# A change to a kernel

A Trainium2 kernel in raw Bass. Each change is traced through the code before it is run; then its result is given, and at the end why.

## The inputs

From the reference program:

~~~python
kernel_name = 'mk_decoder_postln_d1_seqx_r4_6a3bc6'
~~~

The reference program's inputs, by name, type and shape:

~~~text
x: float32 [64, 128, 256]
ctx_1024: float32 [64, 128, 256]
L0_attn_Wq: float32 [256, 256]
L0_attn_Wk: float32 [256, 256]
L0_attn_Wv: float32 [256, 256]
L0_attn_Wf: float32 [256, 256]
L0_attn_bf: float32 [256]
L0_attn_Wg: float32 [256, 256]
L0_attn_Wout: float32 [256, 256]
L0_attn_gamma: float32 [256]
L0_attn_beta: float32 [256]
L0_xattn_Wq: float32 [256, 256]
L0_xattn_bq: float32 [256]
L0_xattn_Wk: float32 [256, 256]
L0_xattn_bk: float32 [256]
L0_xattn_Wv: float32 [256, 256]
L0_xattn_bv: float32 [256]
L0_xattn_Wo: float32 [256, 256]
L0_xattn_bo: float32 [256]
L0_ffn_w_gate: float32 [768, 256]
L0_ffn_w_up: float32 [768, 256]
L0_ffn_w_down: float32 [256, 768]
~~~

## The kernel

This version passes the check below. Parts that the changes do not touch are left out, as marked.

~~~python
from contextlib import ExitStack
import concourse.bass as bass
from concourse import mybir
ALU = mybir.AluOpType
ACT = mybir.ActivationFunctionType
AX = mybir.AxisListType
F32 = mybir.dt.float32
F16 = mybir.dt.float16
BF16 = mybir.dt.bfloat16
I16 = mybir.dt.int16
U16 = mybir.dt.uint16
RMAX = bass.bass_isa.ReduceOp.max
P = 128
B, S, D = 64, 128, 256
H, HD = 16, 16
KC = D // P
HALF = 2
HH = H // HALF
FF = 768
FC = FF // P
# ... lines 21 to 27 left out
class Chain:
    def __init__(self, eng, sem, start=0):
        self.eng, self.sem, self.start, self.n = eng, sem, start, 0
    def did(self, ins):
        ins.then_inc(self.sem, 1)
        self.n += 1
    def wait(self):
        self.eng.wait_ge(self.sem, self.start + self.n)
    def wait_apart(self, seen):
        self.wait()
        self.eng.sem_inc(seen, 1)
def wait_if(eng, sem, value):
    if not (isinstance(value, int) and value <= 0):
        eng.wait_ge(sem, value)
def setup_block(nc, t, w):
    with ExitStack() as ctx:
        def sb(name, shape, dt=F32):
            return ctx.enter_context(nc.sbuf_tensor(name, shape, dt))
        def sem(name):
            return ctx.enter_context(nc.semaphore(name))
# ... lines 48 to 60 left out
        ones = sb("ones_row", [1, P])
        tps = [ctx.enter_context(nc.psum_tensor(f"setup_ps{i}", [P, 512], F32)) for i in range(2)]
        loaded = sem("setup_loaded")
        ident_set = sem("ident_set")
        vec = sem("setup_vec")
        quantised = sem("setup_quantised")
        turned = sem("setup_turned")
        taken = sem("setup_taken")
        row_made = sem("setup_row_made")
        NT = 16 // 4 + 2 * FC * KC // 4 + KC * FC // 4
        with nc.Block() as block:
            @block.sync
            def _(sp):
                for i, name in enumerate(XW):
                    sp.dma_start(raw[:, i], w[name].rearrange("(c p) d -> p c d", p=P)).then_inc(loaded, 16)
                sp.dma_start(rawf[:, 0], w["up"].rearrange("(c p) d -> p c d", p=P)).then_inc(loaded, 16)
                sp.dma_start(rawf[:, 1], w["gate"].rearrange("(c p) d -> p c d", p=P)).then_inc(loaded, 16)
                sp.dma_start(rawd[:], w["down"].rearrange("(c p) d -> p c d", p=P)).then_inc(loaded, 16)
# ... lines 79 to 86 stand in the diff
                for dst, src in (("gamma", "gamma"), ("beta", "beta"), ("bq", "bq"), ("bk", "bk")):
                    sp.dma_start(t[dst][:], w[src].rearrange("(c p) -> p c", p=P), allow_slow_non_contiguous=True).then_inc(loaded, 16)
                for dst in ("bv", "bo"):
                    sp.dma_start(t[dst][:], w[dst].partition_broadcast(P)).then_inc(loaded, 16)
                sp.wait_ge(loaded, 16 * 26)
            @block.gpsimd
            def _(pool):
                nc.gpsimd.memset(t["ident"][:], 0.0).then_inc(ident_set, 1)
                pool.wait_ge(ident_set, 1)
                nc.gpsimd.affine_select(out=t["ident"][:], in_=t["ident"][:], compare_op=ALU.not_equal, fill=1.0,
                                        base=0, pattern=[[-1, P]], channel_multiplier=1).then_inc(ident_set, 1)
            @block.vector
            def _(dve):
                V = nc.vector
                c = Chain(dve, vec)
                dve.wait_ge(ident_set, 2)
                dve.wait_ge(loaded, 16 * 26)
                ident = t["ident"]
# ... lines 105 to 111 stand in the diff
                c.did(V.tensor_reduce(t["pick"][:], ident.rearrange("p (g h) -> p h g", h=H), AX.X, ALU.add))
                c.wait()
                c.did(V.tensor_copy(t["pick_b"][:], t["pick"][:].unsqueeze(2).to_broadcast([P, H, P])))
                c.did(V.tensor_scalar(t["bq"][:], t["bq"][:], 1.0 / HD ** 0.5, None, ALU.mult))
                c.did(V.tensor_scalar(t["gamma"][:], t["gamma"][:], 0.5, None, ALU.mult))
                c.did(V.tensor_scalar(t["beta"][:], t["beta"][:], 0.5, None, ALU.mult))
                for s in range(2):
                    c.did(V.memset(t["v1"][:, s, :, :, HD], 1.0))
                for raw_, s_, r_, ci, nch in ((rawf, su, ru, cu, 2 * FC), (rawd, sd, rd, cd, KC)):
                    flat = raw_.rearrange("p a c d -> p (a c d)") if raw_ is rawf else raw_.rearrange("p c d -> p (c d)")
# ... lines 122 to 124 left out
                    c.wait()
                    c.did(V.tensor_scalar(s_[:], s_[:], 1.0 / 7.0, TINY, ALU.mult, ALU.max))
                    c.wait()
# ... lines 128 to 130 left out
                    c.wait()
                    c.did(V.reciprocal(ci[:], top[:]))
                    c.did(V.tensor_tensor(blocks, blocks, r_[:].unsqueeze(2).to_broadcast([P, nb, QBLOCK]), ALU.mult))
                    c.wait()
# ... lines 135 to 137 left out
                    c.wait()
                    c.did(V.tensor_tensor(blocks, blocks, s_[:].unsqueeze(2).to_broadcast([P, nb, QBLOCK]), ALU.mult))
                    c.wait()
                dve.sem_inc(quantised, 1)
                n = 0
                def bank():
                    nonlocal n
                    n += 1
                    dve.wait_ge(turned, n)
                    return tps[(n - 1) % 2]
                for i in range(4):
                    src = bank()
                    V.tensor_copy(t["w_x"][:, i].rearrange("p k o -> p (k o)"), src[:]).then_inc(taken, 1)
                for hi, lo in ([(t["w_uh"], t["w_ul"])] * (2 * FC * KC // 4) + [(t["w_dh"], t["w_dl"])] * (KC * FC // 4)):
                    src = bank()
# ... lines 153 to 155 left out
                    c.wait()
                    V.tensor_tensor(l_, src[:], h_, ALU.subtract).then_inc(taken, 1)
                dve.wait_ge(row_made, 1)
                c.did(V.tensor_copy(cdt[:], tps[0][0:1, 0:D]))
                c.wait()
                dve.sem_inc(quantised, 1)
# ... lines 162 to 164 left out
            def _(pe):
                T = nc.tensor
                ident = t["ident"]
# ... lines 168 to 179 left out
                up = [rawf[:, a, c_, kc * P:(kc + 1) * P] for kc in range(KC) for a in range(2) for c_ in range(FC)]
                for g in range(len(up) // 4):
                    four(up[4 * g:4 * g + 4])
                dn = [rawd[:, oc, c_ * P:(c_ + 1) * P] for c_ in range(FC) for oc in range(KC)]
                for g in range(len(dn) // 4):
                    four(dn[4 * g:4 * g + 4])
                pe.wait_ge(taken, NT)
                for oc in range(KC):
                    m = T.transpose(tps[0][0:1, oc * P:(oc + 1) * P], cdm[:, oc:oc + 1], ident[:])
                m.then_inc(row_made, 1)
# ... lines 190 to 406 stand in the diff
    NV, NG = 4, 2
    with ExitStack() as ctx:
        def sb(name, shape, dt=F32):
            return ctx.enter_context(nc.sbuf_tensor(name, shape, dt))
        def sem(name):
            return ctx.enter_context(nc.semaphore(name))
        def bank(name):
            return ctx.enter_context(nc.psum_tensor(name, [P, 512], F32))
        xs = sb("att_x", [P, 2, 2, D])
        cs = sb("att_ctx", [P, 2, 2, D])
        os_ = sb("att_o", [P, 2, 2, D])
        xT = sb("att_xT", [P, KC, 2 * P])
# ... lines 419 to 428 left out
        kT = sb("att_kT", [P, 2, KC, 2 * P])
        qT = sb("att_qT", [P, KC, 2 * P])
        qm = sb("att_qm", [P, 2, KC, 2, HH, P])
# ... lines 432 to 452 left out
        a_loaded = [sem(f"a_loaded{i}") for i in range(2)]
# ... lines 454 to 457 left out
        q = {n: sem(n) for n in names}
        def steps(eng, step):
            step(0, 0, 0, True, False)
            with eng.Fori(0, (NP - 2) // 2) as j:
                for u in range(2):
                    step(2 * j + 1 + u, (1 + u) % 2, j + u, True, True)
            step(NP - 1, 1, (NP - 2) // 2, True, True)
            step(NP, 0, NP // 2, False, True)
        def has_next(p, front):
            return front and not (isinstance(p, int) and p == NP - 1)
        with nc.Block() as block:
            @block.sync
            def _(sp):
                def load(pair, slot):
                    rows = bass.ds(2 * pair, 2)
                    for dst, src in ((xs, x_d), (cs, ctx_d), (os_, o_d)):
                        sp.dma_start(dst[:, slot], src[rows].rearrange("b t d -> t b d")).then_inc(a_loaded[slot], 16)
# ... lines 475 to 481 left out
            def _(pe):
                T = nc.tensor
                ident = t["ident"]
# ... lines 485 to 492 left out
                def across(bank_, wt, rhs, done):
                    for oc in range(KC):
                        for kc in range(KC):
                            m = T.matmul(bank_[:, oc * 2 * P:(oc + 1) * 2 * P], wt[:, kc, oc * P:(oc + 1) * P],
                                         rhs[:, kc], start=(kc == 0), stop=(kc == KC - 1))
                    m.then_inc(done, 1)
# ... lines 499 to 504 left out
                def scores(n, s, b):
                    for g in range(4):
                        pe.wait_ge(q["s_taken"], 4 * n + g + 1)
                        for m_ in range(4):
                            h = 4 * g + m_
                            m = T.matmul(SB[g % 2][:, m_ * P:(m_ + 1) * P], qm[:, s, h // HH, b, h % HH],
                                         kT[:, s, h // HH, b * P:(b + 1) * P], start=True, stop=True)
                        m.then_inc(q["s_made"], 1)
# ... lines 513 to 548 left out
                def step(p, s, before, front, attn):
                    n0, so = 2 * p - 2, 1 - s
# ... lines 551 to 604 left out
                act.sem_inc(q["e_ready"], CR)
# ... lines 606 to 794 left out
def feedforward_block(nc, t, g_d, u_d, out_d):
    TOK = 512
# ... lines 797 to 800 left out
    W = HC * TOK
    I_MULT = 65536.0
    with ExitStack() as ctx:
        def sb(name, shape, dt=F32):
            return ctx.enter_context(nc.sbuf_tensor(name, shape, dt))
        def sem(name):
            return ctx.enter_context(nc.semaphore(name))
# ... lines 808 to 819 left out
        banks = [ctx.enter_context(nc.psum_tensor(f"ff_bank{i}", [P, 512], F32)) for i in range(6)]
# ... lines 821 to 842 left out
                    dve.sem_inc(q["part"], 1)
# ... lines 844 to 850 left out
                        V.tensor_scalar(xi[:, s], t["x2"][:, bass.ds(n * BT, BT), :].rearrange("p b d -> p (b d)"),
                                        one(R_X), None, ALU.mult).then_inc(q["whole"], 1)
# ... lines 853 to 881 left out
                    dve.sem_inc(q["part"], 1)
# ... lines 883 to 894 left out
                def _(pool):
                    pool.wait_ge(q["part"], 1)
                    nc.gpsimd.partition_all_reduce(topa[:, 0:1], top1[:, 0:1], P, RMAX).then_inc(q["all"], 1)
                    pool.wait_ge(q["part"], 2)
                    nc.gpsimd.partition_all_reduce(topa[:], top1[:], P, RMAX).then_inc(q["all"], 1)
# ... lines 900 to 934 left out
                    def keep(n):
                        for part in range(2):
                            act.wait_ge(q["turned"], 4 + 2 * n + part + 1)
                            A.activation(xq[:, bass.ds(n, 1), part].rearrange("p a k n -> p (a k n)"),
                                         turnb[part][:], ACT.Copy).then_inc(q["kept"], 1)
# ... lines 940 to 947 left out
        def middle_sweep(name, a, scratch, pre):
            with ExitStack() as c2:
                def sb2(nm, shape, dt=F32):
                    return c2.enter_context(nc.sbuf_tensor(name + nm, shape, dt))
# ... lines 952 to 961 left out
                    def _(pe):
                        with pe.Fori(0, NT) as n:
                            tile = xq[:, bass.ds(n, 1)].rearrange("p a h k n -> p (a h) k n")
                            for c in range(FC):
                                pe.wait_ge(q["rounded"], n * FC + c + 1)
                                chunk_products(nc.tensor, banks[c], a, c, tile, q["made"])
# ... lines 968 to 1000 left out
                                pool.sem_inc(q["seen"], 1)
# ... lines 1002 to 1029 left out
                        dve.sem_inc(q["part"], 1)
# ... lines 1031 to 1059 left out
                        def load(n, s):
                            sp.dma_start(src[:, s], part(scratch[0], n, s)).then_inc(loaded[s], 16)
                        def store(n, s):
                            sp.wait_ge(q["prod"], 2 + 2 * n + s + 1)
                            sp.dma_start(part(scratch[1], n, s), ob[:, s]).then_inc(stored[s], 16)
# ... lines 1065 to 1081 left out
        with ExitStack() as c4:
            def sb4(nm, shape, dt=F32):
                return c4.enter_context(nc.sbuf_tensor("s4_" + nm, shape, dt))
# ... lines 1085 to 1100 left out
            with nc.Block() as block:
# ... lines 1102 to 1105 left out
                    def load(n, s):
                        sp.dma_start(pin[:, s], u_d[bass.ds(n, 1)].rearrange("a p n -> (a p) n")).then_inc(loaded[s], 16)
                    def store(n, s):
                        sp.wait_ge(q["outs"], BT + BT * (n + 1))
                        sp.dma_start(out_d[bass.ds(n * BT, BT)].rearrange("b t d -> t b d"), ob[:, s]).then_inc(stored[s], 16)
# ... lines 1111 to 1125 left out
                def _(act):
                    A = nc.scalar
# ... lines 1128 to 1133 left out
                    def normed(n, s, before):
                        act.wait_ge(stored[s], 16 * (before + 1))
                        act.wait_ge(q["shift"], n + 1)
                        for b in range(BT):
                            A.activation(ob[:, s, b], y[:, s, b * D:(b + 1) * D], ACT.Identity, bias=nb[:, s, b:b + 1],
                                         scale=rs[:, s, b:b + 1]).then_inc(q["outs"], 1)
# ... lines 1140 to 1148 left out
                def _(pe):
                    T = nc.tensor
                    pe.sem_inc(q["made"], 4)
                    with pe.Fori(0, NT // 2) as j:
                        for u in range(2):
                            n = 2 * j + u
                            pe.wait_ge(q["low"], 4 + 2 * n + 2)
                            for b in range(BT):
                                bank_ = banks[2 * u + b // 2][:, b % 2 * D:(b % 2 + 1) * D]
# ... lines 1158 to 1160 left out
                                for c in range(FC):
                                    at = slice(c * TOK + b * S, c * TOK + (b + 1) * S)
# ... lines 1163 to 1169 left out
                def _(pool):
                    G = nc.gpsimd
                    def add(n, s):
                        pool.wait_ge(q["scaled"], 4 + 2 * n + 2)
                        G.tensor_tensor(y[:, s], y[:, s], t["x2"][:, bass.ds(n * BT, BT), :].rearrange("p b d -> p (b d)"),
                                        ALU.add).then_inc(q["added"], 1)
# ... lines 1176 to 1183 left out
                def _(dve):
# ... lines 1185 to 1195 left out
                    def scaled(n, s):
                        wait_if(dve, q["outs"], BT * n)
                        for i in range(2):
                            dve.wait_ge(q["made"], 4 + 2 * n + i + 1)
                            V.tensor_tensor(y[:, s, i * 2 * D:(i + 1) * 2 * D].rearrange("p (b d) -> p b d", b=2),
                                            banks[2 * s + i].rearrange("p (b d) -> p b d", b=2),
                                            t["top_d"][:].unsqueeze(1).to_broadcast([P, 2, D]), ALU.mult).then_inc(q["scaled"], 1)
                    def stats(n, s):
                        c = Chain(dve, q["chain"], n * PER)
                        dve.wait_ge(q["added"], n + 1)
# ... lines 1206 to 1210 left out
                        c.wait()
                        assert c.n == PER
                        V.tensor_scalar(mv[:, s, :, 1], mv[:, s, :, 1], EPS, None, ALU.add).then_inc(q["var"], 1)
                    def shift(n, s):
                        dve.wait_ge(q["rstd"], n + 1)
                        V.scalar_tensor_tensor(nb[:, s], mv[:, s, :, 0], -1.0, rs[:, s], ALU.mult,
                                               ALU.mult).then_inc(q["shift"], 1)
                    def step(n, s, before, first=False, ahead=True):
                        scaled(n, s)
                        if ahead:
                            rounded(n + 2, s, before + 1)
                        stats(n, s)
                        if ahead:
                            low(n + 2, s)
                        shift(n, s)
# ... lines 1226 to 1234 left out
def decoder_layer(nc, x_d, ctx_d, w, out_d):
    with ExitStack() as ctx:
        def sb(name, shape, dt=F32):
            return ctx.enter_context(nc.sbuf_tensor(name, shape, dt))
        NT = B * S // 512
        stats_seen = ctx.enter_context(nc.semaphore("stats_seen"))
        o_d = nc.dram_tensor("rec_scratch", (B, S, D), F32).ap()
        g_d = nc.dram_tensor("gate_scratch", (NT, P, FC * 512), F32).ap()
        u_d = nc.dram_tensor("product_scratch", (NT, P, FC * 512), F32).ap()
        t = {
            "ident": sb("ident", [P, P]), "ident_b": sb("ident_b", [P, P], BF16), "ident_h": sb("ident_h", [P, P], F16),
            "half_pow": sb("half_pow", [P, 4]), "stats_seen": stats_seen,
            "w_uh": sb("w_uh", [P, KC * 2 * FC * P], F16), "w_ul": sb("w_ul", [P, KC * 2 * FC * P], F16),
            "w_dh": sb("w_dh", [P, FC * D], F16), "w_dl": sb("w_dl", [P, FC * D], F16),
            "top_u": sb("top_u", [P, 2 * FC]), "top_d": sb("top_d", [P, D]),
            "x2": sb("x2", [P, B, D]), "x2_top": sb("x2_top", [P, B]),
        }
        with ExitStack() as early:
            def se(name, shape, dt=F32):
# ... lines 1254 to 1261 stand in the diff
                "gamma": se("gamma", [P, KC]), "beta": se("beta", [P, KC]),
                "bq": se("bq", [P, KC]), "bk": se("bk", [P, KC]),
                "bv": se("bv", [P, D]), "bo": se("bo", [P, D]),
                "v1": se("v1", [P, 2, 2, H, HD + 1]),
            })
            setup_block(nc, t, w)
            recurrence_block(nc, t, x_d, o_d)
            attention_block(nc, t, x_d, ctx_d, o_d)
        feedforward_block(nc, t, g_d, u_d, out_d)
# ... lines 1271 to 1291 left out
~~~

## The check

Each version is built for the chip and then run in the instruction-level simulator with its race detector on. The run must end, and the outputs must be finite and agree with the reference within bounds. A version can fail by a data race, a semaphore race, a deadlock, NaN or inf, wrong values, a read of memory that it has not written, or a refusal by the build. The simulator fills memory that was never written with NaN and refuses most reads of bytes that still belong to an earlier tile.

## Change 1, to the kernel above

~~~diff
--- before.py
+++ after.py
@@ -79,8 +79,7 @@
                 for kc in range(KC):
                     rows = slice(kc * P, (kc + 1) * P)
                     for i, name in enumerate(["q", "k", "v", "f"]):
-                        sp.dma_start(t["w_rec"][:, kc, :, i, :],
-                                     w[name][rows].rearrange("p (h c) -> p h c", h=HALF)).then_inc(loaded, 16)
+                        sp.dma_start(t["w_rec"][:, kc, i, :], w[name][rows]).then_inc(loaded, 16)
                     sp.dma_start(t["w_g"][:, kc, :], w["g"][rows]).then_inc(loaded, 16)
                     sp.dma_start(t["w_out"][:, kc, :], w["out"][rows]).then_inc(loaded, 16)
                 sp.dma_start(t["bf_row"][:], w["bf"].rearrange("(a d) -> a d", a=1)).then_inc(loaded, 16)
@@ -105,7 +104,6 @@
                 c.did(V.tensor_copy(t["ident_b"][:], ident[:]))
                 c.did(V.tensor_copy(t["ident_h"][:], ident[:]))
                 c.did(V.memset(ones[:], 1.0))
-                c.did(V.memset(t["ones64"][:], 1.0))
                 c.did(V.memset(t["half_pow"][:], -0.5))
                 c.did(V.tensor_reduce(t["own"][:], ident.rearrange("p (v d) -> p v d", v=HH), AX.X, ALU.add))
                 c.did(V.memset(t["mparts"][:], 0.0))
@@ -190,217 +188,363 @@
                 pe.wait_ge(quantised, 2)
                 T.matmul(tps[1][:, 0:D], ones[:], cdt[:], start=True, stop=True).then_inc(row_made, 1)
 def recurrence_block(nc, t, x_d, o_d):
-    T = 8
-    NB = S // T
-    XS = 4
-    R = 4
-    KV_POOL = (5,)
-    KV_VECTOR = [h for h in range(HH) if h not in KV_POOL]
-    NPJ = 4
-    IJ = HD * HD
-    KEPT = HH - 1
+    NP = B // 2
+    NC = 4
+    CH = P // NC
+    NR = 4
+    SUB = CH // NR
+    FLOOR = -18.0
+    NE = 3 + NR
+    EXPS = NR + NE - 1
+    TAKES = 7
     with ExitStack() as ctx:
         def sb(name, shape, dt=F32):
             return ctx.enter_context(nc.sbuf_tensor(name, shape, dt))
         def sem(name):
             return ctx.enter_context(nc.semaphore(name))
-        xin = sb("rec_x", [P, XS, D])
-        xT = sb("rec_xT", [P, 2, KC, P])
-        qkv = sb("rec_qkv", [P, 2, T, 3, P])
-        gate = sb("rec_gate", [P, 2, T + 1, P])
-        last = sb("rec_last", [P, IJ * (T + 1)])
-        spread = sb("rec_spread", [P, 2, IJ * (T + 1)])
-        outb = sb("rec_out", [P, 2, T, P])
-        tp = [ctx.enter_context(nc.psum_tensor(f"rec_tp{i}", [P, 512], F32)) for i in range(2)]
-        pj = [ctx.enter_context(nc.psum_tensor(f"rec_pj{i}", [P, 512], F32)) for i in range(NPJ)]
-        x_loaded = [sem(f"x_loaded{i}") for i in range(XS)]
-        x_turned = sem("x_turned")
-        xT_ready = sem("xT_ready")
-        projected = sem("projected")
-        qkvg_ready = sem("qkvg_ready")
-        kv_v = sem("kv_v")
-        kv_g = sem("kv_g")
-        scanned = sem("scanned")
-        gates_spread = sem("gates_spread")
-        carried = sem("carried")
-        sq_made = sem("sq_made")
-        summed = sem("summed")
-        stored = [sem(f"stored{i}") for i in range(2)]
-        zeroed = sem("rec_zeroed")
-        CR = 2
-        o_view = o_d.rearrange("b t (h c) -> h b t c", h=HALF)
-        x2_flat = t["x2"].rearrange("p b d -> p (b d)")
-        def states_row(h):
-            return x2_flat[:, h * IJ * (T + 1):(h + 1) * IJ * (T + 1)] if h < KEPT else last[:]
-        def states(h):
-            return states_row(h).rearrange("p (i j t) -> p i j t", i=HD, j=HD)
-        def over(ap, h, axis, n):
-            ap = ap[:, :, h * HD:(h + 1) * HD].rearrange("p t c -> p c t")
-            return ap.unsqueeze(axis).to_broadcast([P, HD, HD, n])
-        def product_kv(eng, engine, i, slot, h, done):
-            eng.wait_ge(summed, HH * i + h + 1)
-            eng.wait_ge(carried, HH * i + h + 1)
-            eng.wait_ge(qkvg_ready, 2 * (NPJ + T * i + T))
-            engine.tensor_tensor(states(h)[:, :, :, 1:], over(qkv[:, slot, :, 2], h, 2, T), over(qkv[:, slot, :, 1], h, 1, T),
-                                 ALU.mult).then_inc(done, 1)
+        def bank(name):
+            return ctx.enter_context(nc.psum_tensor(name, [P, 512], F32))
+        until = sb("rec_until", [P, P])
+        marks = sb("rec_marks", [P, NR + 3, P])
+        sums_of = sb("rec_sums_of", [P, NE, P], F16)
+        parity = sb("rec_parity", [P, 2])
+        eights = sb("rec_eights", [P, P // SUB])
+        sixteens = sb("rec_sixteens", [P, HH])
+        hidden = sb("rec_hidden", [P, NR])
+        ones_row = sb("rec_ones_row", [1, P])
+        ones_col = sb("rec_ones_col", [P, 1])
+        xs = sb("rec_x", [P, 2, 2, D])
+        xT = sb("rec_xT", [P, KC, 2 * P])
+        kT = sb("rec_kT", [P, 2, KC, 2 * P])
+        qm = sb("rec_qm", [P, 2, KC, 2, 2 * P])
+        v = sb("rec_v", [P, 2, 2 * D])
+        zc = sb("rec_z", [P, 2 * D])
+        ez = sb("rec_ez", [P, 2 * D])
+        nl = sb("rec_nl", [P, 2 * D])
+        nh = sb("rec_nh", [P, 2 * D], F16)
+        nlo = sb("rec_nlo", [P, 2 * D], F16)
+        spare = t["x2"].rearrange("p b d -> p (b d)")
+        cut = [0, 2 * (EXPS - NR) * 2 * D, 2 * EXPS * 2 * D, 2 * EXPS * 2 * D + 2 * H * P]
+        e = spare[:, cut[0]:cut[1]].rearrange("p (s k n) -> p s k n", s=2, k=EXPS - NR)
+        um = spare[:, cut[1]:cut[2]].rearrange("p (s r n) -> p s r n", s=2, r=NR)
+        mt = spare[:, cut[2]:cut[3]].rearrange("p (b h n) -> p b h n", b=2, h=H)
+        wa = sb("rec_wa", [P, 2, 2 * D])
+        tmp = sb("rec_tmp", [P, 2 * H, NR + 2, HD])
+        o = sb("rec_o", [P, 2, 2 * D])
+        F = [bank("rec_f0"), bank("rec_f1")]
+        E = [bank("rec_e0"), bank("rec_e1")]
+        M = [bank("rec_m0"), bank("rec_m1")]
+        O = [bank("rec_o0"), bank("rec_o1")]
+        loaded = [sem(f"rec_loaded{i}") for i in range(2)]
+        stored = [sem(f"rec_stored{i}") for i in range(2)]
+        names = """marked consts consts_ready x_made xT_ready vf_made v_ready z_ready ez_ready lg_ready n_ready q_made q_ready
+            k_made k_ready e_made e_ready w_ready mt_made mt_ready o_made o_taken added out_ready""".split()
+        q = {n: sem("rec_" + n) for n in names}
+        def steps(eng, step):
+            step(0, 0, 0, True, False)
+            with eng.Fori(0, (NP - 2) // 2) as j:
+                for u in range(2):
+                    step(2 * j + 1 + u, (1 + u) % 2, j + u, True, True)
+            step(NP - 1, 1, (NP - 2) // 2, True, True)
+            step(NP, 0, NP // 2, False, True)
+        def rows(j):
+            return slice(CH * j, CH * (j + 1))
+        def taken_after(k):
+            return TAKES + min(k, 5) + (2 if k > 5 else 0)
         with nc.Block() as block:
             @block.sync
             def _(sp):
-                for u in range(2):
-                    sp.sem_inc(stored[u], 32)
                 def load(pair, slot):
-                    for k in range(2):
-                        sp.dma_start(xin[k * B:(k + 1) * B, slot, :], x_d[:, bass.ds(pair * 2 + k, 1), :]
-                                     .rearrange("b a d -> b (a d)")).then_inc(x_loaded[slot], 16)
-                def store(i, slot):
-                    sp.wait_ge(summed, HH + HH * (i + 1))
-                    for h in range(HALF):
-                        sp.dma_start(o_view[h][:, bass.ds(i * T, T), :],
-                                     outb[h * B:(h + 1) * B, slot]).then_inc(stored[slot], 16)
-                def load_block(i):
-                    for p in range(XS):
-                        sp.wait_ge(x_turned, CR + XS * (i - 1) + p + 1)
-                        load(XS * i + p, p)
-                for pair in range(XS):
-                    load(pair, pair)
-                load_block(1)
-                with sp.Fori(0, NB // 2 - 1) as j:
+                    sp.dma_start(xs[:, slot], x_d[bass.ds(2 * pair, 2)].rearrange("b t d -> t b d")).then_inc(loaded[slot], 16)
+                def store(pair, slot):
+                    sp.wait_ge(q["out_ready"], pair + 1)
+                    sp.dma_start(o_d[bass.ds(2 * pair, 2)].rearrange("b t d -> t b d"),
+                                 o[:, slot].rearrange("p (b d) -> p b d", b=2)).then_inc(stored[slot], 16)
+                for s in range(2):
+                    sp.sem_inc(stored[s], 16)
+                load(0, 0)
+                load(1, 1)
+                with sp.Fori(0, NP // 2 - 1) as j:
                     for u in range(2):
-                        load_block(2 * j + u + 2)
+                        sp.wait_ge(q["x_made"], 2 * j + u + 1)
+                        load(2 * j + 2 + u, u)
                         store(2 * j + u, u)
-                store(NB - 2, 0)
-                store(NB - 1, 1)
-                for u in range(2):
-                    sp.wait_ge(stored[u], 32 + 16 * NB)
+                store(NP - 2, 0)
+                store(NP - 1, 1)
+                for s in range(2):
+                    sp.wait_ge(stored[s], 16 + 8 * NP)
+            @block.gpsimd
+            def _(pool):
+                G = nc.gpsimd
+                G.memset(until[:], 1.0).then_inc(q["marked"], 1)
+                G.memset(marks[:], 1.0).then_inc(q["marked"], 1)
+                pool.wait_ge(q["marked"], 2)
+                def keep(out, pattern, base):
+                    G.affine_select(out=out, in_=out, compare_op=ALU.is_ge, fill=0.0, base=base, pattern=pattern,
+                                    channel_multiplier=-1).then_inc(q["marked"], 1)
+                keep(until[:], [[1, P]], 0)
+                for r in range(NR):
+                    keep(marks[:, r].rearrange("p (c w) -> p c w", c=NC), [[CH, NC], [0, CH]], SUB * r + SUB // 2 - 1)
+                keep(marks[:, NR].rearrange("p (c w) -> p c w", w=SUB), [[SUB, P // SUB], [0, SUB]], SUB // 2 - 1)
+                keep(marks[:, NR + 1].rearrange("p (c w) -> p c w", c=2), [[2 * CH, 2], [0, 2 * CH]], CH - 1)
+                keep(marks[:, NR + 2], [[0, P]], 2 * CH - 1)
             @block.tensor
             def _(pe):
-                E = nc.tensor
-                pe.sem_inc(x_turned, CR)
-                pe.sem_inc(projected, 3)
-                with pe.Fori(0, NB) as i:
-                    for p in range(T // 2):
-                        pair = i * (T // 2) + p
-                        pe.wait_ge(x_loaded[p % XS], 32 * (i + 1))
-                        pe.wait_ge(xT_ready, pair + 1)
+                T = nc.tensor
+                ident = t["ident"]
+                wr = t["w_rec"]
+                def turn(p, s, before):
+                    pe.wait_ge(loaded[s], 16 * (before + 1))
+                    wait_if(pe, q["k_ready"], p)
+                    for kc in range(KC):
+                        for b in range(2):
+                            m = T.transpose(F[0][:, (2 * kc + b) * P:(2 * kc + b + 1) * P],
+                                            xs[:, s, b, kc * P:(kc + 1) * P], ident[:])
+                    m.then_inc(q["x_made"], 1)
+                def value_gate(p, b):
+                    if b == 0:
+                        wait_if(pe, q["q_ready"], 2 * p)
+                    pe.wait_ge(q["xT_ready"], p + 1)
+                    bank_ = F[1 - b]
+                    for kc in range(KC):
+                        T.matmul(bank_[:], xT[:, kc, b * P:(b + 1) * P], wr[:, kc, 2:4].rearrange("p a d -> p (a d)"),
+                                 start=(kc == 0), stop=False)
+                    T.matmul(bank_[:, D:], ones_row[:], t["bf_row"][:], start=False, stop=True).then_inc(q["vf_made"], 1)
+                def across(p, i, bank_, b, done):
+                    pe.wait_ge(q["v_ready"], 2 * p + b + 1)
+                    pe.wait_ge(q["z_ready"], 2 * p + b + 1)
+                    for oc in range(KC):
                         for kc in range(KC):
-                            m = E.transpose(tp[p % 2][:, kc * P:(kc + 1) * P], xin[:, p % XS, kc * P:(kc + 1) * P],
-                                            t["ident"][:])
-                        m.then_inc(x_turned, 1)
-                        pe.wait_ge(xT_ready, CR + pair + 1)
-                        for k in range(2):
-                            step = i * T + 2 * p + k
-                            pe.wait_ge(qkvg_ready, 2 * step + 2)
-                            for h in range(HALF):
-                                o = pj[(2 * p + k) % NPJ][h * B:(h + 1) * B, :]
-                                for kc in range(KC):
-                                    E.matmul(o, xT[:, p % 2, kc, k * B:(k + 1) * B],
-                                             t["w_rec"][:, kc, h].rearrange("p a c -> p (a c)"),
-                                             start=(kc == 0), stop=False)
-                                m = E.matmul(o[:, 3 * P:], t["ones64"][:], t["bf_row"][:, h * P:(h + 1) * P],
-                                             start=False, stop=True)
-                            m.then_inc(projected, 1)
+                            m = T.matmul(bank_[:, oc * 2 * P:(oc + 1) * 2 * P], wr[:, kc, i, oc * P:(oc + 1) * P],
+                                         xT[:, kc], start=(kc == 0), stop=(kc == KC - 1))
+                    m.then_inc(done, 1)
+                def scores(n, s, b, d):
+                    if b == 0 and d == 0:
+                        pe.wait_ge(q["q_ready"], 2 * n + 2)
+                        pe.wait_ge(q["k_ready"], n + 1)
+                    wait_if(pe, q["mt_ready"], 8 * n + 4 * b + 2 * d)
+                    toks = slice(b * P, (b + 1) * P)
+                    for oc in range(KC):
+                        for u in range(2):
+                            r = rows(2 * d + u)
+                            m = T.matmul(M[u][:, oc * 2 * P:(oc + 1) * 2 * P].rearrange("p (m n) -> p m n", m=2),
+                                         kT[r, s, oc, toks], qm[r, s, oc, :, toks], start=True, stop=True)
+                            if oc == KC - 1:
+                                m.then_inc(q["mt_made"], 1)
+                def exponents(p, s, k):
+                    if k == 0:
+                        pe.wait_ge(q["consts_ready"], 1)
+                        pe.wait_ge(q["n_ready"], 2 * p + 2)
+                        wait_if(pe, q["e_ready"], EXPS * p - 1)
+                    else:
+                        wait_if(pe, q["e_ready"], EXPS * p + (0 if k == 1 else NR + k - 2))
+                    bank_ = E[(s + k) % 2]
+                    for half_ in (nh, nlo):
+                        m = T.matmul(bank_[:], sums_of[:, k], half_[:], start=(half_ is nh), stop=(half_ is nlo))
+                    m.then_inc(q["e_made"], 1)
+                def inside(n, s, b, g):
+                    k = 2 * b + g
+                    if k == 0:
+                        pe.wait_ge(q["w_ready"], 2 + 2 * n + 2)
+                    if g == 0:
+                        pe.wait_ge(q["mt_ready"], 8 * n + 4 * b + 4)
+                    pe.wait_ge(q["o_taken"], TAKES * n + taken_after(k - 2 + 1) if k >= 2 else TAKES * n + 5 + k * 2)
+                    for h in range(HH):
+                        for c in range(NC):
+                            hd = HH * g + h
+                            m = T.matmul(O[k % 2][rows(c), h * NR * HD:(h + 1) * NR * HD].rearrange("p (r i) -> p r i", r=NR),
+                                         mt[rows(c), b, hd, rows(c)],
+                                         e[rows(c), s, 0:NR, b * D + hd * HD:b * D + (hd + 1) * HD], start=True, stop=True)
+                    m.then_inc(q["o_made"], 1)
+                def before_half(n):
+                    pe.wait_ge(q["o_taken"], TAKES * n + taken_after(3))
+                    for b in range(2):
+                        for hd in range(H):
+                            at = slice(b * D + hd * HD, b * D + (hd + 1) * HD)
+                            m = T.matmul(O[0][2 * CH:, at], mt[0:2 * CH, b, hd, 2 * CH:], wa[0:2 * CH, 1, at], start=True, stop=True)
+                    m.then_inc(q["o_made"], 1)
+                def before_quarter(n):
+                    pe.wait_ge(q["o_taken"], TAKES * n + taken_after(4))
+                    for b in range(2):
+                        for hd in range(H):
+                            at = slice(b * D + hd * HD, b * D + (hd + 1) * HD)
+                            for c in (0, 2):
+                                m = T.matmul(O[1][rows(c + 1), at], mt[rows(c), b, hd, rows(c + 1)], wa[rows(c), 0, at],
+                                             start=True, stop=True)
+                    m.then_inc(q["o_made"], 1)
+                def step(p, s, before, front, back):
+                    n, so = p - 1, 1 - s
+                    if front:
+                        turn(p, s, before)
+                    if back:
+                        scores(n, so, 0, 0)
+                    if front:
+                        value_gate(p, 0)
+                    if back:
+                        scores(n, so, 0, 1)
+                    if front:
+                        value_gate(p, 1)
+                    if back:
+                        scores(n, so, 1, 0)
+                    if front:
+                        across(p, 0, F[1], 0, q["q_made"])
+                    if back:
+                        scores(n, so, 1, 1)
+                    if front:
+                        across(p, 1, F[0], 1, q["k_made"])
+                    for k in range(6):
+                        if back:
+                            if k < 4:
+                                inside(n, so, k // 2, k % 2)
+                            elif k == 4:
+                                before_half(n)
+                            else:
+                                before_quarter(n)
+                        if front:
+                            exponents(p, s, k)
+                    if front:
+                        exponents(p, s, 6)
+                steps(pe, step)
             @block.scalar
             def _(act):
                 A = nc.scalar
-                act.sem_inc(xT_ready, CR)
-                act.sem_inc(qkvg_ready, 2 * NPJ)
-                def turn_out(i, p):
-                    pair = i * (T // 2) + p
-                    act.wait_ge(x_turned, CR + pair + 1)
-                    act.wait_ge(projected, 2 * pair + 1)
-                    A.activation(xT[:, p % 2].rearrange("p k n -> p (k n)"), tp[p % 2][:, 0:KC * P],
-                                 ACT.Copy).then_inc(xT_ready, 1)
-                def project_out(i, slot, p):
-                    for s in (2 * p, 2 * p + 1):
-                        act.wait_ge(projected, 3 + T * i + s + 1)
-                        A.activation(qkv[:, slot, s].rearrange("p a c -> p (a c)"), pj[s % NPJ][:, 0:3 * P],
-                                     ACT.Copy).then_inc(qkvg_ready, 1)
-                        A.activation(gate[:, slot, 1 + s], pj[s % NPJ][:, 3 * P:], ACT.Sigmoid).then_inc(qkvg_ready, 1)
-                def carry(i, h):
-                    act.wait_ge(scanned, HH + HH * i + h + 1)
-                    A.activation(states(h)[:, :, :, 0], states(h)[:, :, :, T], ACT.Copy).then_inc(carried, 1)
-                def spread_gates(i, slot, h):
-                    act.wait_ge(qkvg_ready, 2 * (NPJ + T * i + T))
-                    act.wait_ge(scanned, HH * i + HH + h - 1)
-                    A.activation(spread[:, h % 2].rearrange("p (i j t) -> p i j t", i=HD, j=HD),
-                                 over(gate[:, slot], h, 2, T + 1), ACT.Copy).then_inc(gates_spread, 1)
-                def ahead(i, slot):
-                    for h in range(HH):
-                        if h < 2:
-                            turn_out(i + 1, h)
-                        if h == 3:
-                            act.wait_ge(summed, HH * i + HH)
-                        if 3 <= h < 3 + T // 2:
-                            project_out(i + 1, 1 - slot, h - 3)
-                        if h in (3, 4):
-                            turn_out(i + 1, h - 1)
-                        if h < HH - 1:
-                            spread_gates(i, slot, h + 1)
-                        else:
-                            spread_gates(i + 1, 1 - slot, 0)
-                        carry(i, h)
-                act.wait_ge(zeroed, 3)
-                act.sem_inc(carried, HH)
-                turn_out(0, 0)
-                turn_out(0, 1)
-                for p in range(T // 2):
-                    project_out(0, 0, p)
-                    if p + 2 < T // 2:
-                        turn_out(0, p + 2)
-                spread_gates(0, 0, 0)
-                with act.Fori(0, NB // 2 - 1) as j:
-                    for u in range(2):
-                        ahead(2 * j + u, u)
-                ahead(NB - 2, 0)
-                for h in range(HH):
-                    if h < HH - 1:
-                        spread_gates(NB - 1, 1, h + 1)
-                    carry(NB - 1, h)
+                A.preload_act_table_set("natural_log_exp_and_others")
+                def step(p, s, before, front, back):
+                    if not front:
+                        return
+                    act.wait_ge(q["x_made"], p + 1)
+                    A.activation(xT.rearrange("p k n -> p (k n)"), F[0][:], ACT.Copy).then_inc(q["xT_ready"], 1)
+                    act.wait_ge(q["w_ready"], 2 * p) if not isinstance(p, int) or p else None
+                    for b in range(2):
+                        act.wait_ge(q["vf_made"], 2 * p + b + 1)
+                        A.activation(v[:, s, b * D:(b + 1) * D], F[1 - b][:, 0:D], ACT.Copy).then_inc(q["v_ready"], 1)
+                    act.wait_ge(q["z_ready"], 2 * p + 2)
+                    A.activation(ez[:], zc[:], ACT.Exp, scale=-1.0).then_inc(q["ez_ready"], 1)
+                    act.wait_ge(q["ez_ready"], p + 1)
+                    wait_if(act, q["n_ready"], 2 * p)
+                    A.activation(nl[:], ez[:], ACT.Ln, bias=ones_col[:]).then_inc(q["lg_ready"], 1)
+                    act.wait_ge(q["q_made"], p + 1)
+                    for m in range(2):
+                        A.activation(qm[:, s, :, m], F[1].rearrange("p (k n) -> p k n", k=KC), ACT.Copy,
+                                     scale=parity[:, m:m + 1]).then_inc(q["q_ready"], 1)
+                    act.wait_ge(q["k_made"], p + 1)
+                    A.activation(kT[:, s].rearrange("p k n -> p (k n)"), F[0][:], ACT.Copy).then_inc(q["k_ready"], 1)
+                    act.wait_ge(q["o_taken"], TAKES * p if not isinstance(p, int) or p else TAKES)
+                    act.wait_ge(q["e_made"], NE * p + 1)
+                    for r in range(NR):
+                        A.activation(um[:, s, r], E[s][:], ACT.Exp, bias=hidden[:, r:r + 1]).then_inc(q["e_ready"], 1)
+                    for k in range(1, NE):
+                        act.wait_ge(q["e_made"], NE * p + k + 1)
+                        A.activation(e[:, s, k - 1], E[(s + k) % 2][:], ACT.Exp).then_inc(q["e_ready"], 1)
+                act.wait_ge(q["consts_ready"], 1)
+                steps(act, step)
             @block.vector
             def _(dve):
                 V = nc.vector
-                dve.sem_inc(summed, HH)
-                dve.sem_inc(scanned, HH)
-                def kv(j, r, h):
-                    if h in KV_VECTOR:
-                        product_kv(dve, V, R * j + r, r % 2, h, kv_v)
-                def scan(j, r, h):
-                    i = R * j + r
-                    if h in KV_VECTOR:
-                        dve.wait_ge(kv_v, len(KV_VECTOR) * i + KV_VECTOR.index(h) + 1)
-                    else:
-                        dve.wait_ge(kv_g, len(KV_POOL) * i + KV_POOL.index(h) + 1)
-                    dve.wait_ge(carried, HH * i + h + 1)
-                    dve.wait_ge(gates_spread, HH * i + h + 1)
-                    V.tensor_tensor_scan(states_row(h), spread[:, h % 2], states_row(h), 0.0,
-                                         ALU.mult, ALU.add).then_inc(scanned, 1)
-                def total(j, r, h):
-                    dve.wait_ge(sq_made, HH * (R * j + r) + h + 1)
-                    if h == 0:
-                        dve.wait_ge(stored[r % 2], 32 * (R // 2 * j + r // 2 + 1))
-                    V.tensor_reduce(outb[:, r % 2, :, h * HD:(h + 1) * HD].rearrange("p t c -> p c t"),
-                                    states(h)[:, :, :, 1:].rearrange("p i j t -> p i t j"),
-                                    AX.X, ALU.add).then_inc(summed, 1)
-                with dve.Fori(0, NB // R) as j:
-                    for n in range(R * HH + 4):
-                        for stage, late in ((scan, 1), (kv, 0), (total, 4)):
-                            if 0 <= n - late < R * HH:
-                                stage(j, (n - late) // HH, (n - late) % HH)
-            @block.gpsimd
-            def _(pool):
-                G = nc.gpsimd
-                G.memset(gate[:, :, 0], 0.0).then_inc(zeroed, 1)
-                G.memset(x2_flat[:, 0:KEPT * IJ * (T + 1)].rearrange("p (n t) -> p n t", t=T + 1)[:, :, 0], 0.0).then_inc(zeroed, 1)
-                G.memset(last.rearrange("p (n t) -> p n t", t=T + 1)[:, :, 0], 0.0).then_inc(zeroed, 1)
-                with pool.Fori(0, NB // R) as j:
-                    for r in range(R):
-                        i = R * j + r
-                        for h in range(HH):
-                            if h + 2 in KV_POOL:
-                                product_kv(pool, G, i, r % 2, h + 2, kv_g)
-                            pool.wait_ge(carried, HH + HH * i + h + 1)
-                            G.tensor_tensor(states(h)[:, :, :, 1:], states(h)[:, :, :, 1:], over(qkv[:, r % 2, :, 0], h, 1, T),
-                                            ALU.mult).then_inc(sq_made, 1)
+                c = Chain(dve, q["consts"])
+                ident = t["ident"]
+                dve.sem_inc(q["w_ready"], 2)
+                dve.sem_inc(q["o_taken"], TAKES)
+                c.did(V.memset(ones_row[:], 1.0))
+                c.did(V.memset(ones_col[:], 1.0))
+                c.did(V.memset(tmp[:, :, NR:], 0.0))
+                c.did(V.memset(sums_of[:], 0.0))
+                c.did(V.tensor_reduce(sixteens[:], ident.rearrange("p (n w) -> p n w", w=HD), AX.X, ALU.add))
+                c.did(V.tensor_reduce(eights[:], ident.rearrange("p (n w) -> p n w", w=SUB), AX.X, ALU.add))
+                c.wait()
+                c.did(V.tensor_reduce(parity[:], sixteens.rearrange("p (n m) -> p m n", m=2), AX.X, ALU.add))
+                c.did(V.tensor_reduce(hidden[:], eights.rearrange("p (n r) -> p r n", r=NR), AX.X, ALU.add))
+                c.wait()
+                c.did(V.tensor_scalar(hidden[:], hidden[:], -1.0, 300.0, ALU.add, ALU.mult))
+                dve.wait_ge(q["marked"], 2 + 1 + NR + 3)
+                c.did(V.tensor_tensor(sums_of[:, 0], marks[:, NR], until[:], ALU.subtract))
+                for r in range(NR):
+                    upto = slice(0, SUB * (r + 1))
+                    c.did(V.tensor_tensor(sums_of[:, 1 + r].rearrange("p (c w) -> p c w", c=NC)[:, :, upto],
+                                          until.rearrange("p (c w) -> p c w", c=NC)[:, :, upto],
+                                          marks[:, r].rearrange("p (c w) -> p c w", c=NC)[:, :, upto], ALU.subtract))
+                for k, w in ((NR + 1, CH), (NR + 2, 2 * CH)):
+                    parts = [x_.rearrange("p (c m w) -> p c m w", m=2, w=w)
+                             for x_ in (sums_of[:, k], until[:], marks[:, k])]
+                    c.did(V.tensor_tensor(parts[0][:, :, 0], parts[1][:, :, 0], parts[2][:, :, 0], ALU.subtract))
+                    c.did(V.tensor_tensor(parts[0][:, :, 1], parts[2][:, :, 1], parts[1][:, :, 1], ALU.subtract))
+                c.wait()
+                dve.sem_inc(q["consts_ready"], 1)
+                def scores_out(n, b, d):
+                    for u in range(2):
+                        j = 2 * d + u
+                        dve.wait_ge(q["mt_made"], 8 * n + 4 * b + 2 * d + u + 1)
+                        V.tensor_tensor(mt[:, b].rearrange("p (a j m) n -> p j a m n", a=KC, m=2)[:, j],
+                                        M[u].rearrange("p (a m n) -> p a m n", a=KC, m=2),
+                                        until[:].unsqueeze(1).unsqueeze(1).to_broadcast([P, KC, 2, P]),
+                                        ALU.mult).then_inc(q["mt_ready"], 1)
+                def floor(p, b):
+                    if b == 0:
+                        wait_if(dve, q["ez_ready"], p)
+                    dve.wait_ge(q["vf_made"], 2 * p + b + 1)
+                    V.tensor_scalar(zc[:, b * D:(b + 1) * D], F[1 - b][:, D:], FLOOR, None, ALU.max).then_inc(q["z_ready"], 1)
+                def split(p):
+                    dve.wait_ge(q["lg_ready"], p + 1)
+                    wait_if(dve, q["e_made"], NE * p)
+                    V.tensor_copy(nh[:], nl[:]).then_inc(q["n_ready"], 1)
+                    dve.wait_ge(q["n_ready"], 2 * p + 1)
+                    V.tensor_tensor(nlo[:], nl[:], nh[:], ALU.subtract).then_inc(q["n_ready"], 1)
+                def weighted(n, s, part):
+                    if part == 0:
+                        dve.wait_ge(q["e_ready"], EXPS * (n + 1))
+                    out = e[:, s, 0:NR] if part == 0 else wa[:]
+                    src = e[:, s, 0:NR] if part == 0 else e[:, s, NR:]
+                    V.tensor_tensor(out, src, v[:, s].unsqueeze(1).to_broadcast([P, out.shape[1], 2 * D]),
+                                    ALU.mult).then_inc(q["w_ready"], 1)
+                def inside_out(n, s, k):
+                    dve.wait_ge(q["o_made"], 6 * n + k + 1)
+                    if k == 0:
+                        wait_if(dve, q["added"], 2 * n)
+                    V.tensor_tensor(tmp[:, k * HH:(k + 1) * HH, 0:NR], O[k % 2].rearrange("p (h r i) -> p h r i", r=NR, i=HD),
+                                    um[:, s, :, k * HH * HD:(k + 1) * HH * HD].rearrange("p r (h i) -> p h r i", i=HD),
+                                    ALU.mult).then_inc(q["o_taken"], 1)
+                def half_out(n, s):
+                    dve.wait_ge(q["o_made"], 6 * n + 5)
+                    V.tensor_tensor(tmp[2 * CH:, :, NR], O[0][2 * CH:].rearrange("p (h i) -> p h i", i=HD),
+                                    e[2 * CH:, s, NR + 1].rearrange("p (h i) -> p h i", i=HD), ALU.mult).then_inc(q["o_taken"], 1)
+                def quarter_out(n, s):
+                    dve.wait_ge(q["o_made"], 6 * n + 6)
+                    for j in (1, 3):
+                        V.tensor_tensor(tmp[rows(j), :, NR + 1], O[1][rows(j)].rearrange("p (h i) -> p h i", i=HD),
+                                        e[rows(j), s, NR].rearrange("p (h i) -> p h i", i=HD), ALU.mult).then_inc(q["o_taken"], 1)
+                def total(n, s, before):
+                    dve.wait_ge(q["o_taken"], TAKES + TAKES * (n + 1))
+                    V.tensor_tensor(tmp[:, :, 0:3], tmp[:, :, 0:3], tmp[:, :, 3:6], ALU.add).then_inc(q["added"], 1)
+                    out = o[:, s].rearrange("p (h i) -> p h i", i=HD)
+                    dve.wait_ge(stored[s], 16 * (before + 1))
+                    dve.wait_ge(q["added"], 2 * n + 1)
+                    V.tensor_tensor(out, tmp[:, :, 0], tmp[:, :, 1], ALU.add).then_inc(q["added"], 1)
+                    dve.wait_ge(q["added"], 2 * n + 2)
+                    V.tensor_tensor(out, out, tmp[:, :, 2], ALU.add).then_inc(q["out_ready"], 1)
+                def step(p, s, before, front, back):
+                    n, so = p - 1, 1 - s
+                    if back:
+                        scores_out(n, 0, 0)
+                    if front:
+                        floor(p, 0)
+                    if back:
+                        scores_out(n, 0, 1)
+                    if front:
+                        floor(p, 1)
+                    if back:
+                        weighted(n, so, 0)
+                        scores_out(n, 1, 0)
+                        weighted(n, so, 1)
+                        scores_out(n, 1, 1)
+                    if front:
+                        split(p)
+                    if back:
+                        for k in range(4):
+                            inside_out(n, so, k)
+                        half_out(n, so)
+                        quarter_out(n, so)
+                        total(n, so, before if so == 1 else before - 1)
+                steps(dve, step)
 def attention_block(nc, t, x_d, ctx_d, o_d):
     NP = B // 2
     CR = 2
@@ -1254,8 +1398,7 @@
                 return early.enter_context(nc.sbuf_tensor(name, shape, dt))
             t.update({
                 "own": se("own", [P, HH]), "mparts": se("mparts", [P, P // H, H], BF16), "pick": se("pick", [P, H]), "pick_b": se("pick_b", [P, H, P], BF16),
-                "ones64": se("ones64", [1, B]),
-                "w_rec": se("w_rec", [P, KC, HALF, 4, P]),
+                "w_rec": se("w_rec", [P, KC, 4, D]),
                 "bf_row": se("bf_row", [1, D]),
                 "w_g": se("w_g", [P, KC, D]), "w_out": se("w_out", [P, KC, D]),
                 "w_x": se("w_x", [P, 4, KC, D]),
~~~

### Trace

**1. Hunks in order.**
- Setup DMA: `w_rec` is laid out `[P, KC, 4, D]`, still four DMAs per `kc`.
- Setup vector: the `ones64` memset goes.
- `recurrence_block`: replaced by a chunked form. It uses 8 banks (F, E, M, O, two each), e/um/mt inside `x2`, 24 named semaphores plus `loaded[2]` and `stored[2]`, and pools xs, o, qm, kT, v of two slots each.
- `decoder_layer`: the `ones64` tile goes and `w_rec` is reshaped.

**2. Setup.** Does the count 16*26 still hold? Four DMAs per `kc` before and after, so it does. `Chain` waits on its own `n`, so one `did` fewer is harmless. The printed recurrence no longer names `ones64`; its `ones_row` is a local tile written by `V.memset(ones_row[:], 1.0)`.

**3. Space and x2 cuts.** EXPS = 4+7-1 = 10. The cuts are 6144, 10240 and 14336 elements, against B*D = 16384, so they fit. PSUM is 8 banks of [P,512] F32, exactly the eight of 2 KiB. New SBUF tiles are near 58 KiB, in place of old tiles of similar size.

**4. Constants.** Pool increments `marked` by 2 for the memsets, 1 for until, 4 for the marks loop and 3 more: 10. DVE waits for 2+1+NR+3 = 10. `consts_ready` follows `c.wait()`. Does PE read `ones_row` too early? `value_gate` waits on `xT_ready`, which ACT gives only after `act.wait_ge(q["consts_ready"], 1)`; that line closes it.

**5. Arithmetic.** `until[p,t]` is 1 for t>=p. E0 is cum(mid)-cum(t) and e_r is cum(p)-cum(mid); their sum is the decay from key p to token t. With the floor at -18, each log step is at most about 18, and the largest positive exponent is 4*18 = 72, about 1.9e31, finite in fp32. `hidden` gives 0 or -300, so unused rows are multiplied by 0. `tmp[:, :, NR:]` is zeroed for the rows that `half_out` and `quarter_out` never write. The values look right.

**6. F banks.** `turn` writes F[0] after `k_ready` >= p. `across` for k writes F[0] after `v_ready` and `z_ready` reach 2p+2. `value_gate(p,0)` writes F[1] after `q_ready` 2p. PE writes are therefore ordered behind readers. Between readers there is a gap: ACT copies `F[1 - b][:, 0:D]` and DVE floors `F[1 - b][:, D:]`, both after `vf_made` alone. The Trainium skill's PSUM page says that reads by two engines of one bank and quadrant can collide. This is schedule-dependent, and no bytes are shared or written, so it stays a secondary risk.

**7. M and O banks.** In `scores`, row tiles 2d and 2d+1 go to M[0] and M[1], and reuse waits for `mt_ready` 8n+4b+2d. In `inside`, row tile c writes only quadrant c, so different row tiles never share a bank and quadrant. `before_quarter` writes quadrants 1 and 3. Are the `o_taken` thresholds reachable? At n=0, k=0 asks for 5 and k=1 for 7, with 7 given at the start. k=2 asks for `taken_after(1)` = 8, after `inside_out` 0; k=3 asks for 9; the half asks for 10 and the quarter for 11. Each is met by an earlier take.

**8. Loads.** Slot 0 loads pair 0, then pair 2 after `x_made` 1. At p=2 `before` is 1 and PE waits for 32 on `loaded[0]`: two DMAs, met.

**9. Output slots.** SP runs `sp.sem_inc(stored[s], 16)`, so each starts at 16. `store(pair, slot)` waits for `out_ready` pair+1 and then adds 16. The n-th output needs the earlier stores of its slot: the wait should be 16 for n=0 and n=1, and 32 for n=2 and n=3.

DVE calls `total(n, so, before if so == 1 else before - 1)`, and `total` does `dve.wait_ge(stored[s], 16 * (before + 1))`. Does the choice match `steps`?
- j=0, u=0: `step(1, 1, 0)`, n=0, so=0, passed value -1, wait 0 on `stored[0]`. It passes.
- j=0, u=1: `step(2, 0, 1)`, n=1, so=1, passed value 1, wait 32 on `stored[1]`.

`stored[1]` holds 16. Its next increment is the DMA of `store(1, 1)`, which first waits for `out_ready` 2. That second `out_ready` is the last instruction of `total(1)`, behind the wait for 32 on DVE. SP's 16 is given once only, and no other line increments `stored[1]`.

**10. Following the hang.** With DVE stopped inside `total(1, 1, 1)`, `out_ready` stays at 1. SP goes through `store(0, 0)`, may issue `load(3, 1)`, and stops in `store(1, 1)`. PE and ACT run on a little and then stop: PE for DVE's next `mt_ready`, ACT for PE's next `vf_made`. The cycle is DVE waiting for SP's store and SP's store waiting for DVE.

**11. The other slot.** For p=3, so=0, the passed value is 0 and the wait is 16, which the initial increment already meets, though the store of n=0 from `o[:, 0]` may still be reading. That would be a race from n=2 on, but DVE never gets past n=1. A middle trip, p=16, s=0, before=8, so=1, n=15, would ask for 144, where 16+7*16 = 128 is the most available: the same excess of one store.

**12. Weighing.** The circular wait at n=1 is certain on every schedule. The slot-0 race lies behind it, and the paired reads of F are only possible and involve no write. The forecast is that the run stops, with DVE waiting for 32 on `stored[1]` and SP waiting for 2 on `out_ready`.

Verdict before the run: it deadlocks (chance of passing: 3 in 100).

### Result

The version failed with a data race.

~~~text
PsumBankConflict: PSUM bank conflict (core 0): Activation READ(rec_f1) and the earlier DVE READ(rec_f1) both use PSUM bank 1, partitions 0-31, and nothing orders them: the earlier instruction is DVE instruction #74 and engine Activation is only synchronized with DVE instructions through #73.
Prior Instruction I-1910 : DVE TensorScalarPtr wait:S[rec_vf_made]>=1 out=[dt.float32@rec_z_set:[[512, 128], [1, 256]]] in=[dt.float32@rec_f1_set+256:[[512, 128], [1, 256]], -18] op0=AluOpType.max reverse0=False op1=AluOpType.bypass reverse1=False apply_transpose=False is_tensor_scalar_addr=False is_scalar_tensor_tensor=False is_tensor_tensor_scan=False negate_second_output=False  update:S[rec_z_ready]++1
Current Instruction I-1688 : ACT Activation wait:S[rec_vf_made]>=1 out=[dt.float32@rec_v_set:[[1024, 128], [1, 256]]] in=[dt.float32@rec_f1_set:[[512, 128], [1, 256]], 0, 1, 0] func=ActivationFunctionType.Copy  update:S[rec_v_ready]++1
~~~

## Trying a fix

Step 6 found it: DVE's `floor` (I-1910) and Activation's copy (I-1688) both read `rec_f1` on `rec_vf_made` >= 1 alone, though bank 1 needs an order. The ACT copy must wait for `z_ready`. Step 9's swapped slot choice in `total` still deadlocks and is mended too.

~~~diff
--- before.py
+++ after.py
@@ -418,4 +418,5 @@
                     for b in range(2):
                         act.wait_ge(q["vf_made"], 2 * p + b + 1)
+                        act.wait_ge(q["z_ready"], 2 * p + b + 1)
                         A.activation(v[:, s, b * D:(b + 1) * D], F[1 - b][:, 0:D], ACT.Copy).then_inc(q["v_ready"], 1)
                     act.wait_ge(q["z_ready"], 2 * p + 2)
@@ -544,5 +545,5 @@
                         half_out(n, so)
                         quarter_out(n, so)
-                        total(n, so, before if so == 1 else before - 1)
+                        total(n, so, before if so == 0 else before - 1)
                 steps(dve, step)
 def attention_block(nc, t, x_d, ctx_d, o_d):
~~~

Each ACT copy now follows the DVE read of the same bank, for F[1] and F[0]. No cycle arises: `floor(p, b)` needs only `ez_ready` p from the previous ACT step and `vf_made`. In `total`, n = 0, 1, 2, 3 now wait for 16, 16, 32, 32, and n = 31 for 256, which fifteen stores supply. The remaining risk is a fault in later steps that the early stop hid, such as wrong values. Chance of passing: 77 in 100.

The patched version passed the check.

The pass confirms that both patched lines together meet the check; it was not run on a chip. The `z_ready` line cures the bank conflict by fixing one of the two orders. The "must" of the try is too strict: a wait of DVE's `floor` on `v_ready` would order the pair as well (not run). The try's "needs only" leaves out DVE's queue, where for p > 0 `scores_out` of the previous pair stands before each `floor`; the matmuls that it needs stand before PE's wait for the current pair's `v_ready`, so this closes no cycle either. The `vf_made` wait above it and the `2 * p + 2` wait on `z_ready` after the loop are now redundant. No run tested the `total` line alone, and the hang never appeared in a run.

## Why change 1 failed

The deciding rule is on the Trainium skill's PSUM page and in the message: two engines on one bank and quadrant must be ordered, reads against reads included. The check rejects the missing order itself. Before the change ACT alone read `pj` and `tp`, so no two engines read one bank.

For `total`, the rule is that the wait must ask for every earlier store of its slot and for none that itself needs its output.

A chip would be harmed wherever the reads overlap, which one shared release makes likely (not run): the same page reports `PSUM_COLLISION` and mostly wrong data for a ScalarE read with a VectorE read, at disjoint columns too.

The trace in hindsight. Step 6 found the pair and even cited the page, then set it aside: "This is schedule-dependent, and no bytes are shared or written, so it stays a secondary risk." Step 12 repeated that with "only possible and involve no write". What went unchecked is that the check rejects unordered access, whatever the timing, and that sharing no bytes is no excuse on that page. The two equal `vf_made` waits showed that neither read was ordered behind the other on any schedule. The ranking was wrong too: `floor(0, 0)` and the first copy belong to p=0, while the wait for 32 on `stored[1]` comes at p=2.

The recount of steps 9 to 11 holds: the wait is one store too many in slot 1 and one too few in slot 0. That hang was not run, because the conflict came first. The patched version does not have it: `before if so == 0 else before - 1` makes the wait 16 at p=1 and p=2, and 32 at p=3.

Step 3's "similar size" is wrong, without harm: the new tiles take about 56 KiB per partition and the old ones took 74 KiB, so the space still suffices.

To carry over. When two engines access the same quadrant of one PSUM bank, look for an order between them, by a wait of one on the other or through a third engine, even if both only read and their columns differ. Rank such a pair by the first trip that reaches it.
